# A change to a kernel

A Trainium2 kernel in raw Bass. Each change is traced through the code before it is run; then its result is given, and at the end why.

## The inputs

The reference program's inputs, by name, type and shape:

~~~text
L0_attn_a_x: float32 [32, 256, 128]
L0_attn_a_Wq: float32 [128, 128]
L0_attn_a_Wk: float32 [128, 128]
L0_attn_a_Wq2: float32 [128, 128]
L0_attn_a_Wk2: float32 [128, 128]
L0_attn_a_Wv: float32 [128, 128]
L0_attn_a_Wproj: float32 [128, 128]
L0_attn_b_W_charge: float32 [1, 128]
L0_attn_b_b_charge: float32 [1]
L0_attn_b_W_shell: float32 [64, 128]
L0_attn_b_b_shell: float32 [64]
L0_attn_b_omega: float32 [32, 64]
L0_attn_b_rff_bias: float32 [32]
L0_attn_b_W_combine: float32 [64, 320]
L0_attn_b_W_v: float32 [128, 128]
L0_attn_b_b_v: float32 [128]
L0_attn_b_W_out: float32 [128, 128]
L0_attn_b_b_out: float32 [128]
L0_attn_b_log_temp: float32 []
L0_ffn_centroids: float32 [8, 128]
L0_ffn_ln_g: float32 [128]
L0_ffn_ln_b: float32 [128]
L0_ffn_w1: float32 [8, 128, 512]
L0_ffn_b1: float32 [8, 512]
L0_ffn_w2: float32 [8, 512, 128]
L0_ffn_b2: float32 [8, 128]
~~~

## The kernel

This version passes the check below. Parts that the changes do not touch are left out, as marked.

~~~python
import math
from contextlib import ExitStack
import concourse.bass as bass
from concourse import mybir
F32 = mybir.dt.float32
BF16 = mybir.dt.bfloat16
I32 = mybir.dt.int32
U32 = mybir.dt.uint32
U16 = mybir.dt.uint16
ALU = mybir.AluOpType
ACT = mybir.ActivationFunctionType
AX = mybir.AxisListType
# ... lines 13 to 20 left out
E = 8
CAP = TOKENS // E
F = 512
FC = F // P
SLOTS = CAP // P
# ... lines 26 to 38 left out
def wait_apart(eng, semaphore, value, passed):
    eng.wait_ge(semaphore, value)
    eng.sem_inc(passed, 1)
class Chain:
    def __init__(self, eng, sem):
        self.eng, self.sem, self.n = eng, sem, 0
    def __call__(self, ins):
        self.n += 1
        ins.then_inc(self.sem, 1)
        self.eng.wait_ge(self.sem, self.n)
def phase(nc, body, *args):
    used = []
    def sem(name):
        used.append(nc.alloc_semaphore(name))
# ... lines 53 to 56 left out
def build(nc, d):
    with ExitStack() as whole:
        def keep(name, shape, dt=F32):
            return whole.enter_context(nc.sbuf_tensor(name, shape, dt))
        k = {
# ... lines 62 to 66 left out
            "high_key": keep("high_key", [P, E, TILES], U16),
            "low_key": keep("low_key", [P, E, TILES], U16),
# ... lines 69 to 71 left out
            "cent": keep("cent", [P, E]),
# ... lines 73 to 76 left out
            "place": keep("place", [P, 2 * SLOTS, TILES], BF16),
            "eighth": keep("eighth", [P, 2 * SLOTS, TILES], BF16),
# ... lines 79 to 92 left out
            "b_consts": nc.alloc_semaphore("attention_b_consts"),
            "consts": nc.alloc_semaphore("expert_consts"),
            "norm_consts": nc.alloc_semaphore("norm_consts"),
# ... lines 96 to 193 left out
def attention_a(nc, sem, d, k):
# ... lines 195 to 198 left out
    GROUPS = [(0, 1, 0), (1, 1, 0), (0, 1, 1), (1, 1, 1), (0, 0, 0), (0, 0, 1)]
    LAG = 3
    DIAGONAL = [n for n, (keys, queries, half) in enumerate(GROUPS) if keys == queries]
    MASKS = len(DIAGONAL)
    ROOMS = 3
    with ExitStack() as ctx:
# ... lines 205 to 254 left out
        def plan(eng, turn):
            turn(0, 0, 3)
            with eng.Fori(0, (B - 4) // 2) as i:
# ... lines 258 to 264 left out
        def later(g):
            return not isinstance(g, int) or g > 0
        with nc.Block() as block:
# ... lines 268 to 277 left out
            def _(pool):
# ... lines 279 to 281 left out
                def add(g, t):
                    pool.wait_ge(terms_done, 3 * (PER * g + t + 1))
                    if later(g):
# ... lines 285 to 295 left out
                def turn(g, par, more):
                    if more:
                        add(g + 1, 1)
                    for n in DIAGONAL:
                        mask(g, n)
                    if more >= 2:
                        add(g + 2, 0)
                plan(pool, turn)
            @block.scalar
            def _(act):
                def normalise(g):
                    if later(g):
# ... lines 308 to 312 left out
                def copy_xt(g):
                    act.wait_ge(xt_done, g + 1)
                    if later(g):
# ... lines 316 to 332 left out
                def copy_first(g, n):
                    for b in range(2):
                        unit = 2 * (STEPS * g + n) + b
                        act.wait_ge(first_done, unit + 1)
                        if later(g) or n >= 2:
                            act.wait_ge(patt_done, unit - 3)
                        act.activation(first[n % 2][:, b, :], p_first[b][:], ACT.Identity).then_inc(first_copied, 1)
                def copy_z(g):
                    act.wait_ge(z_done, STEPS * (g + 1))
                    if later(g):
# ... lines 343 to 354 left out
                def turn(g, par, more):
                    copy_first(g, 0)
                    copy_first(g, 1)
                    if later(g):
                        copy_z(g - 1)
                    copy_first(g, 2)
                    if more:
                        spread_queries(g + 1, 1 - par, (0, 1))
                    copy_first(g, 3)
                    if more:
                        spread_queries(g + 1, 1 - par, (2, 3))
                    copy_first(g, 4)
                    if more:
                        copy_v(g + 1, 1 - par)
                        copy_keys(g + 1, 1 - par)
                    if more >= 2:
                        copy_xt(g + 2)
                    copy_first(g, 5)
                    if more >= 3:
                        normalise(g + 3)
# ... lines 375 to 377 left out
            def _(dve):
                dve.tensor_reduce(own[:], k["ident"][:].rearrange("p (r j e) -> p j r e", r=4, j=4), AX.XY, ALU.add).then_inc(own_done, 1)
                dve.wait_ge(weights, 128)
                def rotate(g, t):
                    dve.wait_ge(proj_done, PER * g + t + 1)
                    if later(g):
# ... lines 384 to 391 left out
                def product(g, n):
                    for b in range(2):
# ... lines 394 to 396 left out
                        if b == 0 and (later(g) or n >= LAG):
# ... lines 398 to 412 left out
                def turn(g, par, more):
                    product(g, 0)
                    if more:
                        rotate(g + 1, 1)
                    product(g, 1)
                    product(g, 2)
                    if later(g):
                        add_x(g - 1)
                    product(g, 3)
                    product(g, 4)
                    product(g, 5)
                    if more >= 2:
                        rotate(g + 2, 0)
# ... lines 426 to 428 left out
            def _(pe):
                pe.wait_ge(weights, 128)
                def turn_xn(g):
                    pe.wait_ge(xn_done, PER * g + PER)
                    if later(g):
# ... lines 434 to 437 left out
                def projection(g, t):
# ... lines 439 to 441 left out
                    elif later(g):
# ... lines 443 to 456 left out
                def turn_side(g, side):
# ... lines 458 to 460 left out
                    for half in range(HALVES):
                        for t in range(PER):
                            at_col = (half * PER + t) * P
                            mm = pe.transpose(p_turn[:, at_col:at_col + P], roped[:, t, side, half, :], k["ident"][:])
                    mm.then_inc(turned, 1)
                def scores(g, par, n):
                    keys, queries, half = GROUPS[n]
# ... lines 468 to 471 left out
                    if later(g) or n > 0:
                        pe.wait_ge(first_copied, unit)
                    for kind in range(KINDS):
                        for b in range(2):
                            rows = slice(32 * (2 * b + kind), 32 * (2 * b + kind) + 32)
                            if kind and (later(g) or unit + b > 2):
                                pe.wait_ge(patt_done, unit + b - 2)
                            out = p_second[(2 * n + b) % ROOMS] if kind else p_first[b]
                            pe.matmul(out[:], k_t[par][rows, half, keys * P:(keys + 1) * P],
                                      q_t[par][rows, half, :, queries * P:(queries + 1) * P],
                                      start=True, stop=True).then_inc(second_done if kind else first_done, 1)
                def z(g, par, n):
                    keys, queries, half = GROUPS[n]
# ... lines 485 to 488 left out
                    if n == 0:
                        pe.wait_ge(v_copied, PER * g + PER)
                        if later(g):
                            pe.wait_ge(z_copied, g)
                    for b in range(2):
                        for c in range(4):
                            h = 4 * (2 * half + b) + c
# ... lines 496 to 516 left out
                def turn(g, par, more):
                    scores(g, par, 0)
                    if later(g):
                        z(g - 1, 1 - par, 4)
                    if more:
                        projection(g + 1, 1)
                    scores(g, par, 1)
                    if later(g):
                        z(g - 1, 1 - par, 5)
                    scores(g, par, 2)
                    if later(g):
                        output(g - 1)
                    z(g, par, 0)
                    if more:
                        turn_side(g + 1, 0)
                    scores(g, par, 3)
                    z(g, par, 1)
                    if more:
                        values(g + 1)
                    scores(g, par, 4)
                    z(g, par, 2)
                    if more:
                        turn_side(g + 1, 1)
                    if more >= 2:
                        turn_xn(g + 2)
                    scores(g, par, 5)
                    z(g, par, 3)
                    if more >= 2:
                        projection(g + 2, 0)
# ... lines 546 to 549 left out
def normalise_for_experts(nc, sem, d, k, norm_rows, layer):
# ... lines 551 to 553 left out
    with ExitStack() as ctx:
# ... lines 555 to 562 left out
        scores = sb("scores", [P, E, TILES])
        flip = sb("flip", [P, E, TILES], I32)
        key = sb("key", [P, E, TILES], I32)
# ... lines 566 to 574 left out
        def plan(eng, turn):
            with eng.Fori(0, steps // NB - 1) as i:
# ... lines 577 to 582 left out
        with nc.Block() as block:
# ... lines 584 to 590 left out
                def turn(g, b, i):
                    sp.wait_ge(norm_done, GROUP * g + GROUP)
                    sp.dma_start(rows[:, at(GROUP * g, GROUP), :], norm[b][:]).then_inc(stored[b], 16)
# ... lines 594 to 597 left out
            def _(dve):
                def turn(g, b, i):
                    dve.wait_ge(stored[b], ROOM + 16 * i)
                    dve.wait_ge(turned, g + 1)
                    for j in range(GROUP):
                        n = GROUP * g + j
                        dve.tensor_scalar(norm[b][:, j, :], k["x"][:, at(n), :].rearrange("p a e -> p (a e)"), k["rstd_2"][:, at(n)],
                                          k["shift_2"][:, at(n)], ALU.mult, ALU.add).then_inc(norm_done, 1)
                plan(dve, turn)
                dve.wait_ge(scored, steps + 2)
                dve.tensor_scalar(scores[:, :, :], p_sc[:, :].rearrange("p (n e) -> p e n", e=E), 0.0, None, ALU.add).then_inc(kept, 1)
# ... lines 609 to 619 left out
            def _(pe):
                pe.wait_ge(k["norm_consts"], 16 * 3)
                def turn_rows(g, b):
                    pe.wait_ge(norm_done, GROUP * g + GROUP)
                    pe.wait_ge(copied, g + 1)
                    for j in range(GROUP):
                        mm = pe.transpose(p_t[b % 2][:, j * P:(j + 1) * P], norm[b % NB][:, j, :], k["ident"][:])
                    mm.then_inc(turned, 1)
                turn_rows(0, 0)
                def turn(g, b, i):
                    if not isinstance(g, int) or g < steps - 1:
                        turn_rows(g + 1, b + 1)
                    pe.wait_ge(copied, g + 3)
                    for j in range(GROUP):
                        mm = pe.matmul(p_sc[:, at((GROUP * g + j) * E, E)], norm_t[b % 2][:, j, :], k["cent"][:],
                                       start=True, stop=True)
                    mm.then_inc(scored, 1)
# ... lines 637 to 640 left out
                def turn(g, b, i):
                    act.wait_ge(turned, g + NB + 1)
                    act.wait_ge(scored, g + 1)
                    act.activation(norm_t[b % 2][:], p_t[b % 2][:, :].rearrange("p (j q) -> p j q", j=GROUP),
                                   ACT.Identity, bias=k["bias"][:, 0:1], scale=k["gain"][:, 0:1]).then_inc(copied, 1)
                plan(act, turn)
def experts(nc, sem, d, k, norm_rows, ffn_rows, layer):
# ... lines 648 to 653 left out
    with ExitStack() as ctx:
# ... lines 655 to 658 left out
        digits, weight, before = k["digits"], k["weight"], k["before"]
# ... lines 660 to 683 left out
        need = sb("need", [P, 1])
        rank = sb("rank", [P, TILES])
        within = sb("within", [P, TILES])
        chosen = [sb(f"chosen{i}", [P, TILES], BF16) for i in range(2)]
        upto = sb("upto", [P, TILES])
        order = sb("order", [P, TILES])
        slot = sb("slot", [P, TILES])
        slot_i = sb("slot_i", [P, TILES], I32)
        low = sb("low", [P, TILES], I32)
        high = sb("high", [P, TILES], I32)
        low_b = sb("low_b", [P, TILES], BF16)
        high_b = sb("high_b", [P, TILES], BF16)
        lane_of = sb("lane_of", [P, CHUNKS, LOW, per], BF16)
        sixteenth = sb("sixteenth", [P, HIGH, TILES], BF16)
        tile_is = sb("tile_is", [P, HIGH, TILES], BF16)
        tile_of = sb("tile_of", [P, 2, HIGH, TILES], BF16)
        quarters = sb("quarters", [P, LOW])
        fold = sb("fold", [P, 2, 2, SLOTS])
        tok_hi = sb("tok_hi", [P, SLOTS])
        index = [sb(f"index{i}", [P, SLOTS], U32) for i in range(3)]
        w1 = [sb(f"w1_{i}", [P, F]) for i in range(2)]
        w2 = [sb(f"w2_{i}", [P, FC, D]) for i in range(2)]
        b1 = [sb(f"b1_{i}", [P, FC]) for i in range(2)]
        b2 = [sb(f"b2_{i}", [P, D]) for i in range(2)]
        rows = [sb(f"rows{i}", [P, SLOTS, D]) for i in range(2)]
        rows_t = sb("rows_t", [P, CAP])
        hid = sb("hid", [P, FC, CAP])
        first_row = sb("first_row", [P, P])
        yb = [sb(f"yb{i}", [P, SLOTS, D]) for i in range(2)]
        p_cnt = ps("p_cnt")
        p_rank = ps("p_rank")
        p_list = ps("p_list")
        p_t = ps("p_t")
        p_h = [ps(f"p_h{i}") for i in range(2)]
        p_y = [ps(f"p_y{i}") for i in range(2)]
        p_part = p_list[:, 2 * TILES:2 * TILES + LOW]
        p_idx = p_list[:, 2 * TILES + LOW:2 * TILES + LOW + 2 * SLOTS]
        x_done = sem(f"x_done_{tag}")
        wl = [sem(f"expert_loaded{i}_{tag}") for i in range(2)]
        reached = sem(f"reached_{tag}")
        counted = sem(f"counted_{tag}")
        sv = sem(f"search_step_{tag}")
        lv = sem(f"list_step_{tag}")
        prefixed = sem(f"prefixed_{tag}")
        topped = sem(f"topped_{tag}")
        tops_counted = sem(f"tops_counted_{tag}")
        marked = sem(f"marked_{tag}")
        ranked = sem(f"ranked_{tag}")
        chosen_done = sem(f"chosen_{tag}")
        chosen_ranked = sem(f"chosen_ranked_{tag}")
        lanes_done = sem(f"lanes_done_{tag}")
        tiles_done = sem(f"tiles_done_{tag}")
        parts_done = sem(f"parts_done_{tag}")
        parts_copied = sem(f"parts_copied_{tag}")
        listed = sem(f"listed_{tag}")
        index_done = sem(f"index_done_{tag}")
        gathered = [sem(f"gathered{i}_{tag}") for i in range(2)]
        rt_done = sem(f"rows_turned_{tag}")
        rt_copied = sem(f"rows_t_copied_{tag}")
        up_done = sem(f"up_done_{tag}")
        gelu_done = sem(f"gelu_done_{tag}")
        down_done = sem(f"down_done_{tag}")
        y_copied = sem(f"y_copied_{tag}")
        scattered = [sem(f"scattered{i}_{tag}") for i in range(2)]
# ... lines 748 to 758 stand in the diff
            if not isinstance(e, int):
                return True, (e - 1,), True
            lists = () if e == 0 or e > E - 1 else (e - 1,) if e < E - 1 else (e - 1, e)
            return e < E - 1, lists, e >= 2
        def list_of(l, par):
            return index[2] if isinstance(l, int) and l == E - 1 else index[par]
        SETUP = 11
        MARK_LINKS = 1 + 2 * PASSES + 2 * (HALF - 1) + 2 + 4 + 1
        SEARCH_LINKS = MARK_LINKS + 6
        PREFIXES = 2 * (HALF - 2)
        LIST_LINKS = 9
        with nc.Block() as block:
            @block.sync
            def _(sp):
                def turn(e, par, half):
                    if isinstance(e, int) and e >= E:
                        return
                    at = bass.ds(e, 1) if not isinstance(e, int) else slice(e, e + 1)
                    w1_src = d["L0_ffn_w1"][at, :, :].rearrange("a p f -> (a p) f")
                    w2_src = d["L0_ffn_w2"][at, :, :].rearrange("a (p c) n -> (a p) c n", c=FC)
                    b1_src = d["L0_ffn_b1"][at, :].rearrange("a (p c) -> (a p) c", c=FC)
                    b2_src = d["L0_ffn_b2"][at, :].broadcast_to([P, D])
                    if not isinstance(e, int) or e > 1:
                        sp.wait_ge(y_copied, 2 * e - 2)
                    sp.dma_start(w1[par][:], w1_src).then_inc(wl[par], 16)
                    sp.dma_start(w2[par][:], w2_src).then_inc(wl[par], 16)
                    sp.dma_start(b1[par][:], b1_src).then_inc(wl[par], 16)
                    sp.dma_start(b2[par][:], b2_src).then_inc(wl[par], 16)
                plan(sp, turn)
            @block.vector
            def _(dve):
                dve.wait_ge(consts, 16 * 6)
                dve.memset(ones[:], 1.0).then_inc(sv, 1)
                dve.memset(ones_f[:], 1.0).then_inc(sv, 1)
                dve.memset(avail[:], 1.0).then_inc(sv, 1)
                dve.tensor_copy(table[:], digits[:, HALF:PASSES, :, None].broadcast_to([P, HALF, CANDS, WIDE])).then_inc(sv, 1)
                dve.tensor_copy(first_cand[:], digits[:, HALF, :, None].broadcast_to([P, CANDS, WIDE])).then_inc(sv, 1)
                dve.tensor_copy(sixteenth[:, 0:SLOTS, :], eighth[:, 0:SLOTS, :]).then_inc(sv, 1)
                dve.tensor_scalar(sixteenth[:, SLOTS:HIGH, :], eighth[:, 0:SLOTS, :], float(SLOTS), None, ALU.add).then_inc(sv, 1)
                for half in range(2):
                    dve.tensor_reduce(fold[:, half, :, :], k["ident"][:].rearrange("p (c k h s) -> p h k s c", c=4, k=2, h=2)[:, half, :, :, :],
                                      AX.X, ALU.add).then_inc(sv, 1)
                dve.memset(first_row[:], 0.0).then_inc(sv, 1)
                dve.wait_ge(sv, SETUP - 1)
                dve.memset(first_row[0:1, :], 1.0).then_inc(sv, 1)
                dve.wait_ge(sv, SETUP)
                def listing(l, par):
                    done = [0]
                    def link(ins):
                        done[0] += 1
                        ins.then_inc(lv, 1)
                        dve.wait_ge(lv, LIST_LINKS * l + done[0])
                    def slots():
                        dve.wait_ge(chosen_ranked, l + 1)
                        link(dve.tensor_tensor_scan(upto[:], ones_f[:], p_list[:, TILES:2 * TILES], 0.0, ALU.mult, ALU.add))
                        link(dve.tensor_tensor(order[:], upto[:], p_list[:, 0:TILES], ALU.add))
                        link(dve.scalar_tensor_tensor(slot[:], order[:], 1.0, chosen[par][:], ALU.add, ALU.mult))
                    def parts():
                        link(dve.tensor_scalar(slot_i[:], slot[:], -1.0, None, ALU.add))
                        dve.tensor_scalar(low[:], slot_i[:], LOW - 1, None, ALU.bitwise_and).then_inc(lv, 1)
                        done[0] += 1
                        link(dve.tensor_scalar(high[:], slot_i[:], 6, None, ALU.arith_shift_right))
                    def narrow():
                        dve.tensor_copy(low_b[:], low[:]).then_inc(lv, 1)
# ... lines 823 to 827 left out
                    def tiles():
                        if not isinstance(l, int) or l > 0:
                            dve.wait_ge(listed, l)
                        for kind in range(2):
                            dve.tensor_tensor(tile_of[:, kind, :, :], tile_is[:], place[:, kind * SLOTS, None, :].broadcast_to([P, HIGH, TILES]),
# ... lines 833 to 842 left out
                    def result():
                        dve.wait_ge(listed, l + 1)
                        if not isinstance(l, int) or 1 < l < E - 1:
                            dve.wait_ge(scatters_seen, l - 1)
                        dve.tensor_scalar(tok_hi[:], p_idx[:, 0:SLOTS], float(P), None, ALU.mult).then_inc(index_done, 1)
                        dve.wait_ge(index_done, 2 * l + 1)
                        dve.tensor_tensor(list_of(l, par)[:], tok_hi[:], p_idx[:, SLOTS:2 * SLOTS], ALU.add).then_inc(index_done, 1)
                        assert done[0] == LIST_LINKS, done
                    return slots, parts, narrow, tiles_are, tiles, lane_chunk, copy_parts, result
                def turn(e, par, half):
                    seek, lists, _ = does(e)
# ... lines 854 to 861 left out
                    if isinstance(e, int) and e >= E:
                        return
                    at = bass.ds(e, 1) if not isinstance(e, int) else slice(e, e + 1)
                    if not seek:
                        dve.tensor_scalar(chosen[par][:], avail[:], 0.0, None, ALU.is_gt).then_inc(chosen_done, 1)
                        for l in lists:
# ... lines 868 to 874 left out
                    if lists:
                        slots, parts, narrow, tiles_are, tiles, lane_chunk, copy_parts, result = listing(lists[0], 1 - par)
# ... lines 877 to 919 left out
                    link(dve.tensor_tensor_scan(total[:], ones_f[:], p_rank[:, TILES:2 * TILES], 0.0, ALU.mult, ALU.add))
                    link(dve.tensor_tensor(rank[:], total[:], p_rank[:, 0:TILES], ALU.add))
                    link(dve.scalar_tensor_tensor(within[:], rank[:], need[:, 0:1], equal[:], ALU.is_lt, ALU.mult))
                    dve.tensor_tensor(chosen[par][:], within[:], above[:], ALU.add).then_inc(chosen_done, 1)
                    dve.wait_ge(chosen_done, e + 1)
                    link(dve.tensor_tensor(avail[:], avail[:], chosen[par][:], ALU.subtract))
                    assert done[0] == SEARCH_LINKS, done
                plan(dve, turn)
            @block.tensor
            def _(pe):
                pe.wait_ge(consts, 16 * 6)
                pe.wait_ge(sv, SETUP)
                def turn(e, par, half):
                    seek, lists, compute = does(e)
                    c = e - 2
                    rest = compute and (not isinstance(e, int) or c > 0)
                    def turn_rows(h):
                        if h == 0:
                            pe.wait_ge(gathered[par], 16 * SLOTS * half)
                            pe.wait_ge(wl[par], 64 * half)
                        if not isinstance(e, int) or c > 0 or h > 0:
                            pe.wait_ge(rt_copied, 2 * c + h)
                        for j in range(4):
                            mm = pe.transpose(p_t[:, j * P:(j + 1) * P], rows[par][:, 4 * h + j, :], k["ident"][:])
                        mm.then_inc(rt_done, 1)
                    def up(m):
                        f, h = m % FC, m // FC
                        pe.wait_ge(rt_copied, 2 * c + h + 1)
                        if m >= 2:
                            pe.wait_ge(gelu_done, 8 * c + m - 1)
                        pe.matmul(p_h[m % 2][:], w1[par][:, f:F:FC], rows_t[:, h * 512:(h + 1) * 512],
                                  start=True, stop=True).then_inc(up_done, 1)
                    def down(t, c=c, par=par):
                        pe.wait_ge(gelu_done, 8 * c + (4 if t < 4 else 8))
                        if t % 4 == 0 and (not isinstance(c, int) or c > 0):
                            pe.wait_ge(y_copied, 2 * c - 1 + t // 4)
                        pe.matmul(p_y[t // 4][:, (t % 4) * D:(t % 4 + 1) * D], first_row[:], b2[par][:], start=True, stop=False)
                        for f in range(FC):
                            mm = pe.matmul(p_y[t // 4][:, (t % 4) * D:(t % 4 + 1) * D], hid[:, f, t * P:(t + 1) * P], w2[par][:, f, :],
                                           start=False, stop=(f == FC - 1))
                        if t % 4 == 3:
                            mm.then_inc(down_done, 1)
                    def list_chunk(l, n):
                        pe.wait_ge(lanes_done, CHUNKS * l + 2 * n + 2)
                        if n == 0:
                            pe.wait_ge(tiles_done, 2 * l + 2)
                        for j in range(2 * per):
                            t = 2 * n * per + j
                            c = j % 4
                            mm = pe.matmul(p_part[32 * c:32 * c + 32, :], tile_of[:, :, :, t].rearrange("p k h -> p (k h)"),
                                           lane_of[:, t // per, :, t % per], start=(t < 4), stop=(t >= TILES - 4))
                        if n == CHUNKS // 2 - 1:
                            mm.then_inc(parts_done, 1)
                    def list_fold(l):
                        pe.wait_ge(parts_copied, l + 1)
                        for half in range(2):
                            mm = pe.matmul(p_idx[64 * half:64 * half + 64, :], quarters[:], fold[:, half, :, :].rearrange("p k s -> p (k s)"),
                                           start=True, stop=True)
                        mm.then_inc(listed, 1)
                    def rank_chosen(l, lpar):
                        pe.wait_ge(chosen_done, l + 1)
                        if not isinstance(l, int) or l > 0:
                            pe.wait_ge(index_done, 2 * l)
                        pe.matmul(p_list[:, 0:TILES], before[:], chosen[lpar][:], start=True, stop=True)
# ... lines 984 to 998 stand in the diff
                                for q in range(CHUNKS // 2):
                                    list_chunk(E - 2, q)
                                list_fold(E - 2)
                            if lists and n == 8:
                                rank_chosen(E - 1, (E - 1) % 2)
                            if lists and n == 14:
                                for q in range(CHUNKS // 2):
                                    list_chunk(E - 1, q)
                                list_fold(E - 1)
                            piece()
                        return
                    if lists:
                        l = lists[0]
                        for n, chunks in ((3, (0,)), (4, (1,)), (5, (2, 3))):
                            pieces[n] = [lambda q=q: list_chunk(l, q) for q in chunks] + pieces[n]
                        pieces[6] = [lambda: list_fold(l)] + pieces[6]
                    for n in range(PASSES):
                        for q in range(TILES // SPAN):
                            if q % 2 == 0:
                                pe.wait_ge(reached, 2 * PASSES * e + 2 * n + q // 2 + 1)
                            mm = pe.matmul(p_cnt[:, 0:SPAN * CANDS], ones[:],
                                           reach[:, q // 2, :, (q % 2) * SPAN:(q % 2 + 1) * SPAN],
                                           start=(q == 0), stop=(q == TILES // SPAN - 1))
                        mm.then_inc(counted, 1)
                        for piece in pieces[n]:
                            piece()
                        if n == HALF - 1:
                            pe.wait_ge(topped, e + 1)
                            pe.matmul(p_rank[:, 3 * TILES:4 * TILES], ones[:], higher[:], start=True, stop=True).then_inc(tops_counted, 1)
                    pe.wait_ge(marked, e + 1)
                    pe.matmul(p_rank[:, 0:TILES], before[:], equal[:], start=True, stop=True)
                    pe.matmul(p_rank[:, TILES:2 * TILES], ones[:], equal[:], start=True, stop=True)
                    pe.wait_ge(sv, SETUP + SEARCH_LINKS * e + MARK_LINKS)
                    pe.matmul(p_rank[:, 2 * TILES:3 * TILES], ones[:], above[:], start=True, stop=True).then_inc(ranked, 1)
                    for piece in pieces[PASSES]:
                        piece()
                    rank_chosen(e, par)
                    for piece in pieces[PASSES + 1]:
                        piece()
                plan(pe, turn)
            @block.scalar
            def _(act):
                act.wait_ge(k["norm_consts"], 16 * 3)
                for n in range(TILES):
                    act.activation(k["x"][:, n, :], k["x"][:, n, :], ACT.Identity, bias=k["shift"][:, n:n + 1],
                                   scale=k["rstd_1"][:, n:n + 1]).then_inc(x_done, 1)
                def turn(e, par, half):
                    _, _, compute = does(e)
                    if not compute:
                        return
                    c = e - 2
                    later = not isinstance(e, int) or c > 0
                    def copy_rows(h):
                        act.wait_ge(rt_done, 2 * c + h + 1)
                        if later:
                            act.wait_ge(up_done, 8 * c)
                        act.activation(rows_t[:, h * 512:(h + 1) * 512], p_t[:], ACT.Identity, bias=k["bias"][:, 0:1],
                                       scale=k["gain"][:, 0:1]).then_inc(rt_copied, 1)
                    def gelu(m):
                        f, h = m % FC, m // FC
                        act.wait_ge(up_done, 8 * c + m + 1)
                        if later:
                            act.wait_ge(down_done, 2 * c)
                        act.wait_ge(wl[par], 64 * half)
                        act.activation(hid[:, f, h * 512:(h + 1) * 512], p_h[m % 2][:], ACT.Gelu_apprx_tanh,
                                       bias=b1[par][:, f:f + 1]).then_inc(gelu_done, 1)
                    def copy_y(h, c, par):
                        act.wait_ge(down_done, 2 * c + h + 1)
                        if isinstance(c, int) and c == E - 1:
# ... lines 1068 to 1081 stand in the diff
            def _(pool):
                pool.wait_ge(consts, 16 * 6)
                def gather(l, lpar, seen):
                    if not isinstance(l, int) or l > 1:
                        pool.wait_ge(rt_done, 2 * l - 2)
                    if not isinstance(l, int) or 1 < l < E - 1:
                        pool.wait_ge(scattered[lpar], 16 * SLOTS * seen)
                        pool.sem_inc(scatters_seen, 1)
                    wait_apart(pool, index_done, 2 * l + 2, wait_passed)
                    for j in range(SLOTS):
                        pool.indirect_dma_start(rows[lpar][:, j, :], None, norm_rows,
                                                bass.IndirectOffsetOnAxis(ap=list_of(l, lpar)[:, j:j + 1], axis=0)).then_inc(gathered[lpar], 16)
                def scatter(c, par, half, h):
                    part = slice(h * SLOTS // 2, (h + 1) * SLOTS // 2)
                    wait_apart(pool, y_copied, 2 * c + h + 1, wait_passed)
                    for j in range(part.start, part.stop):
                        pool.indirect_dma_start(ffn_rows, bass.IndirectOffsetOnAxis(ap=list_of(c, par)[:, j:j + 1], axis=0),
                                                yb[par][:, j, :], None).then_inc(scattered[par], 16)
# ... lines 1100 to 1114 stand in the diff
def add_rows(nc, sem, k, rows_dram, out, layer):
    tag = f"r{layer}"
    steps = 8
    per = TILES // steps
    with ExitStack() as ctx:
        buf = [ctx.enter_context(nc.sbuf_tensor(f"buf{i}_{tag}", [P, per, D], F32)) for i in range(4)]
        loaded = [sem(f"rows_loaded{i}_{tag}") for i in range(4)]
        added = sem(f"rows_added_{tag}")
        measured = sem(f"rows_measured_{tag}")
        stored = sem(f"out_stored_{tag}")
        rows = rows_dram.rearrange("(n p) d -> p n d", p=P)
        out_v = out.rearrange("b (t p) d -> p (b t) d", p=P) if out is not None else None
        with nc.Block() as block:
            @block.sync
            def _(sp):
                for g in range(steps):
                    if g >= 4:
                        sp.wait_ge(added, g - 3)
                    sp.dma_start(buf[g % 4][:], rows[:, g * per:(g + 1) * per, :]).then_inc(loaded[g % 4], 16)
            if out is not None:
                @block.scalar
                def _(act):
                    for g in range(steps):
                        act.wait_ge(added, g + 1)
                        act.dma_start(out_v[:, g * per:(g + 1) * per, :], k["x"][:, g * per:(g + 1) * per, :]).then_inc(stored, 16)
                    act.wait_ge(stored, 16 * steps)
            @block.vector
            def _(dve):
                for g in range(steps):
                    dve.wait_ge(loaded[g % 4], 16 * (g // 4) + 16)
                    part = k["x"][:, g * per:(g + 1) * per, :]
                    dve.tensor_tensor(part, part, buf[g % 4][:], ALU.add).then_inc(added, 1)
                    if out is None:
                        dve.wait_ge(added, g + 1)
                        for n in range(g * per, (g + 1) * per):
                            dve.bn_stats(k["halves"][:, n, :], k["x"][:, n, :]).then_inc(measured, 1)
def attention_b(nc, sem, d, k):
    with ExitStack() as outer:
        def keep(name, shape, dt=F32):
            return outer.enter_context(nc.sbuf_tensor(f"{name}_ab", shape, dt))
        values = keep("values", [P, TILES, D])
        phases = keep("phases", [P, TILES, 2, RFF])
        powers = keep("powers", [P, TILES, NM])
        decay = k["decay"]
        features(nc, d, k, sem, values, phases, powers, decay)
        attend(nc, d, k, sem, values, phases, powers, decay)
def features(nc, d, k, sem, values, phases, powers, decay):
    W = FEAT + D
    TURN = 2 * PI
    steps = TILES // GROUP
    with ExitStack() as ctx:
        def sb(name, shape, dt=F32):
            return ctx.enter_context(nc.sbuf_tensor(f"{name}_fe", shape, dt))
        def ps(name):
            return ctx.enter_context(nc.psum_tensor(f"{name}_fe", [P, 512], F32))
        w_all = k["w_all"]
        w_shell = k["w_shell"]
        omega_t = k["omega_t"]
        b_shell = k["b_shell"]
        b_all = k["b_all"]
        b_rff = k["b_rff"]
        temp = k["temp"]
        small = [sb(f"small{i}", [P, 1]) for i in range(6)]
        a = [sb(f"a{i}", [P, GROUP, D]) for i in range(2)]
# ... lines 1179 to 1205 left out
        def plan(eng, turn):
            with eng.Fori(0, steps // 2 - 1) as i:
# ... lines 1208 to 1213 left out
        with nc.Block() as block:
# ... lines 1215 to 1220 left out
            def _(pe):
# ... lines 1222 to 1225 left out
                def turn_rows(g, par, i):
                    pe.wait_ge(a_done, GROUP * g + GROUP)
                    pe.wait_ge(copied[par], ROOM + i)
                    for j in range(GROUP):
                        mm = pe.transpose(p_t[par][:, j * P:(j + 1) * P], a[par][:, j, :], k["ident"][:])
                    mm.then_inc(turned[par], 1)
                turn_rows(0, 0, 0)
                def turn(g, par, i, more):
                    if more:
                        turn_rows(g + 1, 1 - par, i + par)
                    pe.wait_ge(copied[par], ROOM + i + 1)
                    pe.wait_ge(kept, ROOM + 4 * g)
                    for j in range(GROUP):
                        mm = pe.matmul(p_f[par][j // 2][:, (j % 2) * 256:(j % 2) * 256 + W], a_t[par][:, j, :], w_all[:],
                                       start=True, stop=True)
                    mm.then_inc(made[par], 1)
# ... lines 1242 to 1257 left out
                def turn(g, par, i, more):
                    if more:
                        normalise(g + 1, 1 - par, i + par)
                    act.wait_ge(turned[par], ROOM + i + 1)
                    act.wait_ge(made[par], ROOM + i)
                    act.activation(a_t[par][:], p_t[par][:, :].rearrange("p (j q) -> p j q", j=GROUP),
                                   ACT.Identity).then_inc(copied[par], 1)
# ... lines 1265 to 1276 left out
            def _(dve):
# ... lines 1278 to 1288 left out
                def turn(g, par, i, more):
                    dve.wait_ge(made[par], ROOM + i + 1)
                    for half in range(2):
                        part = at(GROUP * g + 2 * half, 2)
                        src = p_f[par][half][:, :].rearrange("p (t w) -> p t w", t=2)
                        dve.tensor_tensor(feat[:, part, :], src[:, :, 0:FEAT],
                                          b_all[:, None, 0:FEAT].broadcast_to([P, 2, FEAT]), ALU.add).then_inc(kept, 1)
                        dve.tensor_tensor(values[:, part, :], src[:, :, FEAT:W],
                                          b_all[:, None, FEAT:W].broadcast_to([P, 2, D]), ALU.add).then_inc(kept, 1)
                    dve.wait_ge(kept, ROOM + 4 + 4 * g + 4)
                    shell = feat[:, at(GROUP * g, GROUP), 0:SHELL]
                    dve.wait_ge(ss_done, ROOM + g)
                    dve.tensor_tensor(sq[:], shell, shell, ALU.mult).then_inc(squared, 1)
                    dve.wait_ge(squared, g + 1)
                    dve.tensor_reduce(ss[:, at(GROUP * g, GROUP)], sq[:], AX.X, ALU.add).then_inc(ss_done, 1)
# ... lines 1304 to 1320 left out
def attend(nc, d, k, sem, values, phases, powers, decay):
    KC = 3
    with ExitStack() as ctx:
# ... lines 1324 to 1372 left out
        def plan(eng, turn):
            turn(0, 0)
            with eng.Fori(0, (B - 4) // 2) as i:
# ... lines 1376 to 1414 left out
                def turn(g, par):
                    if there(g + 2):
                        products(g + 2, par)
                    if there(g + 1):
                        values_and_bias(g + 1, 1 - par)
# ... lines 1420 to 1466 left out
                def turn(g, par):
                    if there(g + 1):
                        combine(g + 1, 1 - par)
                    if there(g + 2):
                        turn_products(g + 2, par)
                    turn_probs(g, par)
                    if there(g + 1):
                        scores(g + 1, 1 - par)
                    if there(g - 1):
                        output(g - 1, 1 - par)
                    mix(g, par)
# ... lines 1478 to 1505 left out
                def turn(g, par):
                    exponentials(g, par)
                    if there(g + 1):
                        copy_phi(g + 1, 1 - par)
                    if there(g + 2):
                        copy_products(g + 2, par)
                    copy_o(g, par)
# ... lines 1513 to 1541 left out
                def turn(g, par):
                    copy_probs(g, par)
                    if there(g + 1):
                        logits(g + 1, 1 - par)
                    if there(g - 1):
                        add(g - 1, 1 - par)
# ... lines 1548 to 1568 left out
def _constants():
# ... lines 1570 to 1587 left out
    place = np.zeros((P, 2, SLOTS, TILES), np.float32)
    place[:, 0] = np.arange(TILES)
    place[:, 1] = p[:, None, None]
    c["c_place"] = place.reshape(P, 2 * SLOTS, TILES).astype(bfloat16)
    c["c_eighth"] = np.broadcast_to(np.tile(np.arange(SLOTS), 2)[None, :, None], (P, 2 * SLOTS, TILES)).astype(bfloat16)
# ... lines 1593 to 1618 left out
~~~

## The check

Each version is built for the chip and then run in the instruction-level simulator with its race detector on. The run must end, and the outputs must be finite and agree with the reference within bounds. A version can fail by a data race, a semaphore race, a deadlock, NaN or inf, wrong values, a read of memory that it has not written, or a refusal by the build. The simulator fills memory that was never written with NaN and refuses most reads of bytes that still belong to an earlier tile.

## Change 1, to the kernel above

~~~diff
--- before.py
+++ after.py
@@ -748,11 +748,11 @@
         scatters_seen = sem(f"scatters_seen_{tag}")
         wait_passed = sem(f"passed_{tag}")
         def plan(eng, turn):
-            for e in range(3):
+            for e in range(5):
                 turn(e, e % 2, e // 2)
-            with eng.Fori(0, (E - 4) // 2) as i:
-                turn(2 * i + 3, 1, i + 1)
-                turn(2 * i + 4, 0, i + 2)
+            with eng.Fori(0, (E - 6) // 2) as i:
+                turn(2 * i + 5, 1, i + 2)
+                turn(2 * i + 6, 0, i + 3)
             for e in range(E - 1, E + 2):
                 turn(e, e % 2, e // 2)
         def does(e):
@@ -984,15 +984,14 @@
                         pe.matmul(p_list[:, TILES:2 * TILES], ones[:], chosen[lpar][:], start=True, stop=True).then_inc(chosen_ranked, 1)
                     pieces = [[] for _ in range(PASSES + 2)]
                     if compute:
-                        pieces = [[], [], [], [lambda: turn_rows(0)], [lambda: turn_rows(1), lambda: up(0)],
-                                  [lambda: up(1)], [lambda: up(2), lambda: up(3)], [lambda: up(4), lambda: up(5)],
-                                  [lambda: up(6), lambda: up(7), lambda: down(0)],
-                                  [lambda: down(1), lambda: down(2), lambda: down(3)]]
+                        pieces = [[], [], [], [lambda: turn_rows(0)], [lambda: turn_rows(1)], [lambda: up(0)], [lambda: up(1)],
+                                  [lambda: up(2), lambda: up(3)], [lambda: up(4), lambda: up(5)], [lambda: up(6), lambda: up(7)]]
                     if rest:
-                        pieces[0] = [lambda: down(4, c - 1, 1 - par), lambda: down(5, c - 1, 1 - par)]
-                        pieces[1] = [lambda: down(6, c - 1, 1 - par), lambda: down(7, c - 1, 1 - par)]
+                        late = [lambda t=t: down(t, c - 1, 1 - par) for t in range(SLOTS)]
+                        for n, some in enumerate((late[0:2], late[2:4], late[4:6], late[6:7], late[7:8])):
+                            pieces[n] = some + pieces[n]
                     if isinstance(e, int) and e == E + 1:
-                        pieces.append([lambda t=t: down(t) for t in range(4, 8)])
+                        pieces.append([lambda t=t: down(t) for t in range(SLOTS)])
                     if not seek:
                         for n, piece in enumerate(sum(pieces, [])):
                             if lists and n == 4:
@@ -1068,14 +1067,14 @@
                             act.wait_ge(scattered[par], 16 * SLOTS * (half - 1))
                         act.activation(yb[par][:, 4 * h:4 * h + 4, :], p_y[h][:, :].rearrange("p (t n) -> p t n", n=D),
                                        ACT.Identity).then_inc(y_copied, 1)
-                    if later:
-                        copy_y(1, c - 1, 1 - par)
-                    copy_rows(0)
-                    copy_rows(1)
+                    for h in range(2):
+                        if later:
+                            copy_y(h, c - 1, 1 - par)
+                        copy_rows(h)
                     for m in range(8):
                         gelu(m)
-                    copy_y(0, c, par)
                     if isinstance(e, int) and e == E + 1:
+                        copy_y(0, c, par)
                         copy_y(1, c, par)
                 plan(act, turn)
             @block.gpsimd
@@ -1100,15 +1099,15 @@
                 def turn(e, par, half):
                     _, lists, compute = does(e)
                     if compute and (not isinstance(e, int) or e > 2):
-                        scatter(e - 3, 1 - par, half, 1)
+                        for h in range(2):
+                            scatter(e - 3, 1 - par, half, h)
                     if lists:
                         gather(lists[0], 1 - par, half - 1 + par)
                     for l in lists[1:]:
                         gather(l, par, half)
-                    if compute:
-                        scatter(e - 2, par, half, 0)
                     if isinstance(e, int) and e == E + 1:
-                        scatter(e - 2, par, half, 1)
+                        for h in range(2):
+                            scatter(e - 2, par, half, h)
                 plan(pool, turn)
                 for par in range(2):
                     pool.wait_ge(scattered[par], 16 * SLOTS * (E // 2))
~~~

### Trace

1. Hunks in order.
 - `plan` (five engines): turns 0..4 are unrolled, one Fori trip gives e=5,6, then 7,8,9.
 - PE `pieces`: downs leave the expert's own turn; all eight of expert c-1 go to entries 0..4 of the next turn, transposes and ups shift. This touches `p_y`, `p_t`, `p_h`, `hid`, `down_done`.
 - PE tail, e=9: all eight downs.
 - ACT: both `copy_y` of c-1 interleave with `copy_rows` of c. This touches `yb`, `rows_t`, `y_copied`, `rt_copied`.
 - Pool: both halves of scatter(e-3) run ahead of the gather; the scatter in the own turn goes. This touches `scattered`, `index`, `yb`.

2. Plan arithmetic. E=8, so `(E - 6) // 2` = 1 trip with i=0: `turn(5, 1, 2)` and `turn(6, 0, 3)`. Parities 5%2=1, 6%2=0 and halves 5//2=2, 6//2=3 agree. Turns 3 and 4 are ints now; `does(3)` gives True, (2,), True, as the symbolic branch would. The sequence 0..9 is complete.

3. Are downs still legal one turn later? `down(t, c - 1, 1 - par)` reads `w2[1-par]` and `b2[1-par]`. Sync reloads them for expert e after `sp.wait_ge(y_copied, 2 * e - 2)`, i.e. after both halves of expert e-2 are copied, and those follow its downs. The reload happens during turn e+1 and is needed in turn e+2 at `wl[par] >= 64*half`. No overwrite and no cycle there. `hid`: `gelu` of c waits `down_done, 2 * c`, which covers all downs of c-1. `p_y`: t=0 waits `y_copied` 2(c-1)-1 and t=4 waits 2(c-1), the preceding expert's copies. Those close.

4. ACT against PE in a middle turn, e=5, c=3. PE order: d0..d6 of expert 2, tr0, d7, tr1, up0... ACT order: copy_y(0,2) on `down_done` 5 (after d3), copy_rows(0) on `rt_done` 7 (after tr0), copy_y(1,2) on `down_done` 6 (after d7), copy_rows(1) on `rt_done` 8. tr1 waits `rt_copied` 7, which copy_rows(0) supplies. d7 waits for gelus of expert 2, issued in the previous turn. No cycle between these two.

5. `yb` reuse. `copy_y` waits on `scattered` only for c == E-1. For the others the order runs through gather(c), which waits `scattered[lpar], 16 * SLOTS * seen`. At e=5: gather(4, 0, 2-1+1=2) needs 256 on `scattered[0]`, experts 0 and 2. scatter(2) stands in the same turn, both halves before the gather. The count agrees with l//2 = 2. Ordered. The same chain, through `scatters_seen`, protects the index list which scatter(2) reads and result(4) overwrites.

6. That chain now reaches further: gather(l) needs the second half of scatter(l-2), which needs d7 of expert l-2 in this very turn. Who waits on it? `dve.wait_ge(scatters_seen, l - 1)` in `result`, and then PE in `rank_chosen`: `pe.wait_ge(index_done, 2 * l)`. In a seeking turn `rank_chosen(e, par)` comes after `pieces[PASSES]`. The replaced list has ten entries, which matches `PASSES + 2` with PASSES=8, so d7 in entry 4 comes well before it. `list_fold` in entry 6 also comes after d7, and `result` waits on `listed` first. Seeking turns are free of a cycle by the printed lines.

7. Turn 7 does not seek. It flattens `sum(pieces, [])` and inserts list work at fixed positions. The new flat list for c=5 is:
 - 0..3: d0,d1,d2,d3 of expert 4
 - 4,5: d4,d5
 - 6: d6
 - 7: tr0
 - 8: d7
 - 9: tr1
 - 10..17: up0..up7.
 Before the change, positions 0..3 held d4..d7, so all of expert 4 was finished before n==4. Now `if lists and n == 8: rank_chosen(E - 1, (E - 1) % 2)` is issued before `piece()` number 8, which is d7.

8. Follow rank_chosen(7,1) on PE.
 - It waits `index_done >= 14`. Each result adds 2, so results 0..6 are required.
 - result(6) has 1 < 6 < 7, so before its first increment DVE waits `scatters_seen >= 5`.
 - Pool does `sem_inc(scatters_seen, 1)` once for each of gathers 2..6; the fifth is in gather(6), called in turn 7 with lpar 0 and seen = 3-1+1 = 3.
 - That increment follows `wait_ge(scattered[0], 16*8*3 = 384)`. Experts 0, 2 and 4 contribute 128 each, so every scatter DMA of expert 4 is needed.
 - scatter(4, ..., h=1) waits `y_copied >= 2*4+1+1 = 10`.
 - The tenth `y_copied` is copy_y(1,4) on ACT, which waits `down_done >= 10`.
 - The tenth `down_done` is attached to d7 of expert 4 (`if t % 4 == 3`).
 - d7 is behind rank_chosen(7) in PE's program.
 The cycle is closed.

9. Can any other increment break it? Could `scattered[0]` reach 384 from elsewhere? Only `scatter` increments it; scatter(6) is in turn 9, behind gather(6) on Pool. Could `down_done` reach 10 early? Expert 4's h=0 gives 9 and nothing else increments it. `rank_chosen` takes the wait because l=7 > 0. Lines of DVE's non-seeking branch are left out, but any position for result(6) still meets its own `scatters_seen` wait. The PE queue's pull-ahead is for LDWEIGHTS only; the Trainium skill's TensorE page says matmuls stay in program order, and a wait holds those behind it.

10. Would something fail sooner? Gathers reuse `rows` after `rt_done, 2 * l - 2`; for l=6 that is 10, met by turn 6. `gathered` counts are unchanged. `index[2]` serves expert 7 alone, and `index[1]` for expert 5 is untouched until its scatter in turn 8. The late closures read `c` and `par`, which the turn does not rebind, and `t=t` is bound. The tail at e=9 runs all downs, then two copies, then two scatters; its counts are consistent, though never reached.

11. Weighing. The memory orders examined hold, and the loop turns advance. In turn 7 PE waits for `index_done` 14 while the d7 which that value depends on stands one position later. This is independent of timing, so the forecast is a hang in the expert phase at e=7, with PE, DVE, Pool and ACT waiting on each other.

Verdict before the run: it deadlocks (chance of passing: 3 in 100).

### Result

The version deadlocked.

~~~text
DeadlockException: Deadlock detected!
simulate(): machine quiescent with 52 timeline(s) still parked — deadlock:
  core 0 I-3475: parked on SemWait { wait: SyncWait { sync_type: semaphore, id: 130, ant_name: Some("y_copied_e0"), wait_mode: sem_ge_imm, wait_value: Some(10), wait_reg: None }, receive_overhead_ns: 0 }
  core 0 I-4518: parked on SemWait { wait: SyncWait { sync_type: semaphore, id: 133, ant_name: Some("scatters_seen_e0"), wait_mode: sem_ge_imm, wait_value: Some(5), wait_reg: None }, receive_overhead_ns: 7 }
  core 0 I-5903: parked on SemWait { wait: SyncWait { sync_type: semaphore, id: 122, ant_name: Some("index_done_e0"), wait_mode: sem_ge_imm, wait_value: Some(14), wait_reg: None }, receive_overhead_ns: 29 }
[cut]
~~~

## Trying a fix

Step 8 found it: `y_copied_e0` 10 is the wait of `scatter(4, ..., 1)`, `scatters_seen_e0` 5 that of `result(6)`, and `index_done_e0` 14 that of `rank_chosen(7)`. The repair must issue piece 8, the last down of expert 4, before `rank_chosen(7)`.

~~~diff
--- before.py
+++ after.py
@@ -999,5 +999,5 @@
                                     list_chunk(E - 2, q)
                                 list_fold(E - 2)
-                            if lists and n == 8:
+                            if lists and n == 9:
                                 rank_chosen(E - 1, (E - 1) % 2)
                             if lists and n == 14:
~~~

With `n == 9`, piece 8 lets `copy_y(1, 4)`, the scatter, `gather(6)` and `result(6)` run before `rank_chosen(7)` needs them; `turn_rows(0)` is needed beside it, and it is piece 7. The ranking stays between `list_fold(6)` and the chunks of list 7 at 14, so the shared PSUM bank keeps its order. `gather(7)` needs `rt_done` 12 from piece 9, which follows without a cycle. The risk is a fault in turns 8 and 9, unreached so far. Chance of passing: 88 in 100.

The patched version passed the check.

The pass confirms that `rank_chosen(7)` behind piece 8 ends the hang, and turns 8 and 9, unreached before, ran clean. It does not show the behaviour on a chip, where the patched version was not run. The patch cures the fault: the deferral of the downs stays whole, and the ranking is issued just one piece later. The insertions at 4 and 14 need no change. One reading of the message above is not supported: `y_copied_e0` 10 is also what Sync awaits in turn 6, at `sp.wait_ge(y_copied, 2 * e - 2)`. The number I-3475 is lower than those of the DVE and PE waits, and Sync's block stands before theirs while Pool's stands after, so that line is more likely Sync's wait than the wait of `scatter(4, ..., 1)`. Both waits lack the same `copy_y(1, 4)`, so the cycle of step 8 is unchanged. Where DVE calls `result(6)` in turn 7 stands in left-out lines; that it needs nothing from `rank_chosen(7)` is borne out by the message, in which DVE had reached the `scatters_seen_e0` wait while PE stood at `rank_chosen(7)`, and by the pass.

## Why change 1 failed

The rule comes from the code: PE runs its program in order, so a wait placed ahead of the instruction that would satisfy it never ends. The Trainium skill's TensorE page says that matmuls stay in program order.

The same `n == 8` stands in the passing kernel. There `pieces[0]` and `pieces[1]` put d4 to d7 at positions 0 to 3, ahead of it.

A chip would hang too (not run), because the semaphore cycle does not depend on timing.

The trace in hindsight. The forecast of a deadlock was right. Steps 7 and 8 decided it, and both hold. Step 9 leaned on the left-out DVE branch for where result(6) is called, and said that any position meets the wait; DVE did park at that wait. The pass of the patched version also supports the memory orders of steps 3 to 6 and the tail in step 10, as far as the simulator goes.

To carry over. When work is deferred into a later turn whose list is flattened, recount the fixed positions at which other calls are inserted. For each inserted wait, follow its producers back across the engines and check that none stands later on the same queue.
